# A change to a kernel

A Trainium2 kernel in raw Bass. Each change is traced through the code before it is run; then its result is given, and at the end why.

## The inputs

The reference program's inputs, by name, type and shape:

~~~text
x: float32 [16, 64, 512]
ctx_4096: float32 [16, 64, 512]
pos_BxS2: int32 [16, 64]
mask_BxSxS2_ik0: int32 [16, 64, 64]
mask_1x1xSxS2_ff0: float32 [1, 1, 64, 64]
g_xattn: float32 [2]
g_ffn: float32 [2]
L0_xattn_Wq: float32 [512, 4096]
L0_xattn_Wk: float32 [512, 1024]
L0_xattn_Wv: float32 [512, 1024]
L0_xattn_Wo: float32 [4096, 512]
L0_ffn_gate_w: float32 [16, 512]
L0_ffn_u: float32 [896, 512]
L0_ffn_g: float32 [896, 512]
L0_ffn_d: float32 [512, 896]
L1_xattn_Wq: float32 [4096, 512]
L1_xattn_Wk: float32 [1024, 512]
L1_xattn_Wv: float32 [1024, 512]
L1_xattn_Wo: float32 [512, 4096]
L1_xattn_q_norm_w: float32 [128]
L1_xattn_k_norm_w: float32 [128]
L1_ffn_A: float32 [4, 16, 512]
L1_ffn_B: float32 [4, 512, 16]
L1_ffn_Wr: float32 [4, 512]
~~~

## The kernel

This version passes the check below. Parts that the changes do not touch are left out, as marked.

~~~python
from contextlib import ExitStack
import concourse.bass as bass
import numpy as np
from concourse import mybir
P = 128
B, S, E = 16, 64, 512
T = B * S
NT = T // P
KC = E // P
H, G, D = 32, 8, 128
J = H // G
GB = 4
# ... lines 13 to 15 left out
PAIRS = NT // 2
# ... lines 17 to 47 left out
def build(nc, x, ctx_t, pos, mask0, mask1, gate_in, wq0, wq1, wk0, wk1, wv0, wv1, wo0, wo1, up_t, rglu_t, down_t,
# ... lines 49 to 62 left out
    with stack:
# ... lines 64 to 70 left out
        hT_hi, hT_lo = alloc(stack, ("hT_hi", [P, KC, T], FR), ("hT_lo", [P, KC, T], FR))
# ... lines 72 to 166 left out
        ln_signals = {"sd": 2, "rs": 2} | dict.fromkeys(("stats", "moments", "normed", "transposed", "hi", "lo"), NT)
        att = [Stage("att")]
        att.append(Stage("att", att[0], att_signals))
        lns = [Stage("ln")]
# ... lines 171 to 213 left out
        def ln_turn(pe, c, i):
            pe.wait_ge(*c("normed", i + 1))
            if i >= 2:
                pe.wait_ge(*c("lo", i - 1))
            for k in range(KC):
                last = nc.tensor.transpose(ps_h[i % 2][:, k * P:(k + 1) * P], ln_buf[:, i % 2, k * P:(k + 1) * P], ident[:, :])
            last.then_inc(c["transposed"], 1)
        def ln_high(act, c, i):
            act.wait_ge(*c("transposed", i + 1))
            nc.scalar.activation(hT_hi[:, :, i * P:(i + 1) * P], ps_h[i % 2].rearrange("p (k t) -> p k t", k=KC),
                                 ACT.Copy).then_inc(c["hi"], 1)
        def ln_low(dve, c, i):
            dve.wait_ge(*c("hi", i + 1))
            nc.vector.tensor_tensor(hT_lo[:, :, i * P:(i + 1) * P], ps_h[i % 2].rearrange("p (k t) -> p k t", k=KC),
                                    hT_hi[:, :, i * P:(i + 1) * P].bitcast(F32), ALU.subtract).then_inc(c["lo"], 1)
# ... lines 229 to 404 left out
        def kv_pe(pe):
# ... lines 406 to 409 left out
            for k in range(KC):
                parts = (("hi", "hi"), ("hi", "lo"), ("lo", "hi"))
                for ctx_part, w_part in parts:
# ... lines 413 to 415 left out
                    elif w_part == "lo":
# ... lines 417 to 428 left out
            for n in range(LATE):
# ... lines 430 to 432 left out
                for i in range(NT) if n else range(4, NT):
# ... lines 434 to 449 left out
                    if n == 4 and i < NT // 2:
                        ln_turn(pe, lns[0], 2 * i)
                        ln_turn(pe, lns[0], 2 * i + 1)
# ... lines 453 to 476 left out
        def kv_act(act):
# ... lines 478 to 492 left out
            for n in range(LATE):
# ... lines 494 to 500 left out
                for i in range(NT):
# ... lines 502 to 511 left out
                    if n == 4 and i < NT // 2:
                        ln_high(act, lns[0], 2 * i)
                        ln_high(act, lns[0], 2 * i + 1)
# ... lines 515 to 615 left out
        def second_first_scores(lay, g, h):
            return lay == 1 and isinstance(g, int) and (g, h) == (0, 1)
# ... lines 618 to 732 left out
        def att_pe(pe, lay, beside):
# ... lines 734 to 755 left out
            def square_sums(u, h):
                pe.wait_ge(*c("q_sq", 4 * u + 4))
                pe.wait_ge(*c("q_rot", 4 * u + 3))
                squares = q_sq.rearrange("p j (t c q) -> p c t j q", t=PAIRS, c=4)
                for k in range(4):
                    last = nc.tensor.matmul(sums_bank(h)[k * QB:(k + 1) * QB, :], ones[:, 0:QB], squares[:, k], start=True, stop=True)
                last.then_inc(c["ssq"], 1)
            def score(u, h, g):
                pe.wait_ge(*c("q_rot", 4 * u + 4))
                pe.wait_ge(*c(f"k_in{h}", 16 * (g + 1)))
                if not (isinstance(u, int) and u == 0):
                    pe.wait_ge(*c("s_turned", u))
                elif lay:
                    pe.wait_ge(*lns[2]("lo", NT))
                for t in range(PAIRS):
                    for par in range(2):
                        b = (2 * t + par) * S
                        last = nc.tensor.matmul(ps_s[par * S:(par + 1) * S, t * JS:(t + 1) * JS], kT[:, h, b:b + S], qT[:, h, :, b:b + S],
                                                start=True, stop=True)
                last.then_inc(c["scored"], 1)
            def values(u, h, g):
                pe.wait_ge(*c("p_hi", u + 1))
                pe.wait_ge(*c("p_lo", u + 1))
                pe.wait_ge(*c("v_in", 32 * (g + 1)))
                closing = isinstance(u, int) and u >= 2 * G - 2
                if isinstance(u, int) and u == 0:
                    if lay == 0:
                        pe.wait_ge(kv["v_lo"], 2 * NT * NB)
                    else:
                        pe.wait_ge(lora["a_mean"], 1)
                elif not closing:
                    pe.wait_ge(*c("y_added", 4 * u))
                for half in range(2):
                    if closing:
                        pe.wait_ge(*c("y_added", 4 * u - 2 + half if u < 2 * G - 1 else 4 * u - 3 + 2 * half))
                    for tt in range(2):
                        t = 2 * half + tt
                        cols = slice(t * JS, (t + 1) * JS)
                        for n, (v_part, p_part) in enumerate(((v_hi, p_hi), (v_hi, p_lo), (v_lo, p_hi))):
                            for par in range(2):
                                rows = slice(par * S, (par + 1) * S)
                                last = nc.tensor.matmul(ps_b[2 * half + par][:, tt * JS:(tt + 1) * JS], v_part[rows, h * PAIRS + t, :],
                                                        p_part[rows, cols], start=n == 0, stop=n == 2)
                                if tt == 1 and n == 2:
                                    last.then_inc(c["o_done"], 1)
            def project_out(u, h, g, t):
                if t % 2 == 0:
                    pe.wait_ge(*c("o_hi", 4 * u + t + 2))
                    pe.wait_ge(*c("o_lo", 4 * u + t + 2))
                if t == 0 and h == 0:
                    pe.wait_ge(*c("wo_hi", 4 * g + 4))
                    pe.wait_ge(*c("wo_lo", 4 * g + 4))
                for j in range(J):
                    hi, lo = wo_parts(lay, g, j)
                    last = three(out_bank(u, t)[:, :], o_hi[:, t, j, :], o_lo[:, t, j, :], hi, lo, j == 0, j == J - 1)
                last.then_inc(c["y_done"], 1)
            def step(g, h, do_project, do_score, do_finish, next_wq):
                us, up = 2 * g + h - 1, 2 * g + h - 2
                if before_closing(lay, g, h):
                    return
                if lay == 0 and isinstance(g, int) and (g, h) == (0, 0):
                    kv_late_tile(pe, 0)
                    kv_late_tile(pe, 1)
                    kv_keys_t(pe, NB - 1, NT - 1)
                    project(0, 0, 0)
                    project(0, 0, 1)
                    kv_late_tile(pe, 2)
                    project(0, 0, 2)
                    project(0, 0, 3)
                    kv_late_tile(pe, 3)
                    kv_late_tile(pe, 4)
                    return
                if first_scores(lay, g, h):
                    score(0, 0, 0)
                    project(0, 1, 0)
                    kv_late_tile(pe, 5)
                    project(0, 1, 1)
                    kv_late_tile(pe, 6)
                    kv_late_tile(pe, 7)
                    project(0, 1, 2)
                    project(0, 1, 3)
                    return
                if lay == 0 and isinstance(g, int) and (g, h) == (1, 0):
                    project(1, 0, 0)
                    project(1, 0, 1)
                    score(1, 1, 0)
                    values(0, 0, 0)
                    project(1, 0, 2)
                    project(1, 0, 3)
# ... lines 845 to 859 stand in the diff
                    project(g, h, 1)
                    if at_first:
                        ln_turn(pe, lns[2], PAIRS)
                        ln_turn(pe, lns[2], PAIRS + 1)
# ... lines 864 to 869 stand in the diff
                    project(g, h, 3)
# ... lines 871 to 877 stand in the diff
                pe.wait_ge(*lns[0]("lo", NT))
            else:
                pe.wait_ge(*lns[2]("lo", PAIRS))
            att_steps(pe, step)
            last = 2 * G - 1
            if lay:
                square_sums(last - 1, 0)
                score(last - 1, 0, G - 1)
                project(G - 1, 1, 0)
            else:
                project(G - 1, 1, 0)
                score(last - 1, 0, G - 1)
            project(G - 1, 1, 1)
            project(G - 1, 1, 2)
            values(last - 2, 1, G - 2)
            project(G - 1, 1, 3)
            project_out(last - 2, 1, G - 2, 0)
            if lay:
                square_sums(last, 1)
                score(last, 1, G - 1)
                project_out(last - 2, 1, G - 2, 1)
            else:
                project_out(last - 2, 1, G - 2, 1)
                score(last, 1, G - 1)
            project_out(last - 2, 1, G - 2, 2)
            for n in range(2):
                if n and lay:
                    lora_turn(pe, 0)
                values(last - 1 + n, n, G - 1)
                project_out(last - 2 + n, 1 - n, G - 2 + n, PAIRS - 1)
                for t in range(PAIRS if n else PAIRS - 1):
                    project_out(last - 1 + n, n, G - 1, t)
                    for i in LN_BESIDE[t] if n and lay == 0 else ():
                        ln_turn(pe, lns[1], i)
                    beside(n, t)
        def att_act(act, lay, beside):
            c = att[lay]
            def wo_high(g, j):
                act.wait_ge(*c("wo_in", 16 * (g + 1)))
                if not (isinstance(g, int) and g in (0, G - 1)):
                    act.wait_ge(*c("y_done", 8 * g))
                nc.scalar.activation(wo_parts(lay, g, j)[0], wo_raw[:, j, :], ACT.Copy).then_inc(c["wo_hi"], 1)
            def queries(u, h, j):
                act.wait_ge(*c("q_done", 4 * u + j + 1))
                if j == 0 and not (isinstance(u, int) and u == 0):
                    act.wait_ge(*c("ssq", u))
                bank = query_bank(lay, h, j)
                nc.scalar.activation(q_sq[:, j, :], bank[:, :], ACT.Square).then_inc(c["q_sq"], 1)
                nc.scalar.activation(qT[:, h, j, :], bank[:, :], ACT.Copy, scale=qk_w[:, 0:1]).then_inc(c["q_rot"], 1)
            def norms(u):
                act.wait_ge(*c("ssq_all", u + 1))
                if not (isinstance(u, int) and u == 0):
                    act.wait_ge(*c("s_scaled", u))
                nc.scalar.activation(r_q[:, :], r_s[:, :], ACT.Ln, bias=eps_rms[:, 0:1]).then_inc(c["r_ln"], 1)
                act.wait_ge(*c("r_ln", u + 1))
                nc.scalar.activation(r_q[:, :], r_q[:, :], ACT.Exp, bias=zero_b[:, 0:1], scale=-0.5).then_inc(c["r_q"], 1)
            def last_sums(u):
                act.wait_ge(*c("ssq_t", u + 1))
                sums_of = r_t.rearrange("p (n q) -> p n q", q=QB)
                for k in range(4):
                    for qh in range(2):
                        src = 2 * (k // 2) + qh
                        last = nc.scalar.activation(r_s[k * QB:(k + 1) * QB, qh * NQ // 2:(qh + 1) * NQ // 2],
                                                    sums_of[src * QB:(src + 1) * QB, :, 0], ACT.Copy)
                last.then_inc(c["ssq_all"], 1)
            def exponentials(u):
                act.wait_ge(*c("s_shifted", u + 1))
                nc.scalar.activation(p_sb[:, :], s_sb[:, :], ACT.Exp, bias=zero_b[:, 0:1],
                                     scale=1.0 if lay else Q_SCALE).then_inc(c["p_exp"], 1)
            def probs_high(u):
                act.wait_ge(*c("p_turned", u + 1))
                if not (isinstance(u, int) and u == 0):
                    act.wait_ge(*c("o_done", 4 * u))
                nc.scalar.activation(p_hi[:, :], pT[:, :], ACT.Copy).then_inc(c["p_hi"], 1)
            def out_high(u, n):
                half, par = divmod(n, 2)
                act.wait_ge(*c("o_done", 4 * u + n + 1))
                if isinstance(u, int) and u >= 2 * G - 2 and n == 2:
                    act.wait_ge(*c("y_done", 4 * u))
                nc.scalar.activation(o_hi[:, 2 * half:2 * half + 2, :, par * S:(par + 1) * S],
                                     ps_b[n].rearrange("p (t j q) -> p t j q", t=2, j=J), ACT.Copy).then_inc(c["o_hi"], 1)
            def output_copy(u, t):
                if t == 0:
                    act.wait_ge(*c("wo_lo", 4 * G))
                act.wait_ge(*c("y_done", 4 * u + t + 1))
                nc.scalar.activation(wo_raw[:, t, :], ps_b[t][:, :], ACT.Copy, scale=gates[:, 0:1]).then_inc(c["y_added"], 1)
            def step(g, h, do_project, do_score, do_finish, next_wq):
                uq, us, up = 2 * g + h, 2 * g + h - 1, 2 * g + h - 2
                if lay == 0 and isinstance(g, int) and (g, h) == (0, 0):
                    kv_values_hi(act, LATE, 0)
                    kv_values_hi(act, LATE, 1)
                    kv_stage_keys(act, NB - 1, NT - 1)
                    kv_values_hi(act, LATE, 2)
                    kv_values_hi(act, LATE, 3)
                    kv_values_hi(act, LATE, 4)
                    act.wait_ge(prep["gates_in"], 16)
                    nc.scalar.activation(gates[:, :], gates_in[:, :], ACT.Tanh, bias=zero_b[:, 0:1]).then_inc(prep["gates"], 1)
                    return
                if first_scores(lay, g, h):
                    kv_values_hi(act, LATE, 5)
                    exponentials(0)
                    att_wq_high(act, 0, 1, 0)
                    kv_values_hi(act, LATE, 6)
                    att_wq_high(act, 0, 1, 1)
                    kv_values_hi(act, LATE, 7)
                    att_wq_high(act, 0, 1, 2)
                    att_wq_high(act, 0, 1, 3)
                    probs_high(0)
                    for j in range(J):
                        wo_high(0, j)
                    return
# ... lines 989 to 997 stand in the diff
                    if second_first_scores(lay, g, h) and j == 2:
                        exponentials(us)
                    if j == 3 and do_finish:
                        for n in range(4):
                            out_high(up, n)
                        if before_closing(lay, g, h):
                            exponentials(us)
                    if do_project and lay:
                        if not (query_ahead and j == 0) and not (isinstance(g, int) and (g, h, j) == (1, 0, 0)):
# ... lines 1007 to 1016 stand in the diff
                    exponentials(us)
                if last_group(g, h):
                    for j in range(J):
                        wo_high(G - 1, j)
                if next_wq:
                    att_wq_high(act, lay, g + 1, 3)
                if last_step(lay, g, h):
                    last_sums(us + 1)
                    norms(us + 1)
                if lay == 0 and before_closing(lay, g, h):
                    output_copy(up, 0)
                    output_copy(up, 1)
                if do_score:
                    probs_high(us)
                if lay == 0 and before_closing(lay, g, h):
                    output_copy(up, 2)
                if second_first_scores(lay, g, h):
                    lora_mean_act(act)
                    queries(uq + 1, 0, 0)
            if lay:
                nc.scalar.preload_act_table_set("natural_log_exp_and_others")
                act.wait_ge(*c("qk_w", 1))
            att_steps(act, step)
            last = 2 * G - 1
            out_high(last - 1, 0)
            out_high(last - 1, 1)
            exponentials(last)
            out_high(last - 1, 2)
            out_high(last - 1, 3)
            beside(0, -1)
            probs_high(last)
            if lay == 0:
                nc.scalar.preload_act_table_set("sqrt_and_others")
            else:
                lora_x_act(act, 0)
            for n in range(4):
                out_high(last, n)
            beside(1, -1)
            if lay:
                return
            ln_sd(act, lns[1], 0)
            for t in range(PAIRS):
                for i in LN_BESIDE[t]:
                    ln_high(act, lns[1], i)
                beside(1, t)
        def att_pool(pool, lay):
            c = att[lay]
            def wo_low(g, j):
                pool.wait_ge(*c("wo_hi", 4 * g + j + 1))
                hi, lo = wo_parts(lay, g, j)
                nc.gpsimd.tensor_tensor(lo, wo_raw[:, j, :], hi.bitcast(F32), ALU.subtract).then_inc(c["wo_lo"], 1)
            def rotate(u, h, j):
                pool.wait_ge(*c("q_read", 4 * u + j + 1))
                if isinstance(u, int) and (u, j) == (0, 0):
                    pool.wait_ge(kv["k_spilled"], 16 * KEY_SPILLS[4])
                nc.gpsimd.tensor_tensor(qT[:, h, j, :], q_t1[:, j % 2, :], q_t2[:, j % 2, :], ALU.add).then_inc(c["q_rot"], 1)
            def step(g, h, do_project, do_score, do_finish, next_wq):
                uq, us = 2 * g + h, 2 * g + h - 1
                def added(j):
                    if do_project and lay == 0:
                        rotate(uq, h, j)
                def split(wo, wq):
                    for j in wo if do_finish and h == 0 and not (isinstance(g, int) and g == 1) else ():
                        wo_low(g - 1, j)
                    for j in wq if next_wq else ():
                        att_wq_low(pool, lay, g + 1, j)
                if first_scores(lay, g, h):
                    att_shift(pool, lay, us)
                    added(0)
                    split((), (0,))
                    att_normalise(pool, lay, us)
                    added(1)
                    split((), (1,))
                    added(2)
                    split((), (2,))
                    added(3)
                    split((), (3,))
                    return
                if second_first_scores(lay, g, h):
                    for j in range(J):
# ... lines 1097 to 1122 left out
                if do_score and lay:
# ... lines 1124 to 1130 left out
                if do_score and not before_closing(lay, g, h):
# ... lines 1132 to 1134 left out
                if do_score:
# ... lines 1136 to 1140 left out
                if do_score and not before_closing(lay, g, h):
# ... lines 1142 to 1152 left out
        def att_dve(dve, lay, beside):
# ... lines 1154 to 1171 left out
            def turn_sums(u, h):
                dve.wait_ge(*c("ssq", u + 1))
                nc.vector.transpose(r_t[:, :], sums_bank(h)[:, :]).then_inc(c["ssq_t"], 1)
                if isinstance(u, int) and u == 2 * G - 1:
                    return
                dve.wait_ge(*c("ssq_t", u + 1))
                if not (isinstance(u, int) and u == 0):
                    dve.wait_ge(*c("r_ln", u))
                sums_of = r_t.rearrange("p (n q) -> p n q", q=QB)
                for k in range(4):
                    for qh in range(2):
                        src = 2 * (k // 2) + qh
                        last = nc.vector.tensor_copy(r_s[k * QB:(k + 1) * QB, qh * NQ // 2:(qh + 1) * NQ // 2],
                                                     sums_of[src * QB:(src + 1) * QB, :, 0])
                last.then_inc(c["ssq_all"], 1)
            def scale_scores(u):
                dve.wait_ge(*c("r_q", u + 1))
                dve.wait_ge(*c("s_turned", u + 1))
                sc = s_sb.rearrange("p (n a k) -> p n a k", a=2, k=QB)
                factors = r_q.rearrange("p (a n) -> p n a", a=2).unsqueeze(3).to_broadcast([P, NQ // 2, 2, QB])
                nc.vector.tensor_tensor(sc, sc, factors, ALU.mult).then_inc(c["s_scaled"], 1)
            def with_other(dst, src, op):
                for k in range(4):
                    own, other = slice(k * QB, (k + 1) * QB), slice((k ^ 1) * QB, ((k ^ 1) + 1) * QB)
                    last = nc.vector.tensor_tensor(dst[own, :], src[own, :], src[other, :], op)
                return last
            def maxima(u):
                dve.wait_ge(*c("s_masked", u + 1))
                nc.vector.tensor_reduce(mx_a[:, :], s_sb.rearrange("p (n k) -> p n k", k=QB), AX, ALU.max).then_inc(c["mx_part"], 1)
                dve.wait_ge(*c("mx_part", u + 1))
                with_other(mx_c, mx_a, ALU.max).then_inc(c["s_max"], 1)
            def sums(u):
                dve.wait_ge(*c("p_exp", u + 1))
                nc.vector.tensor_reduce(sm_a[:, :], p_sb.rearrange("p (n k) -> p n k", k=QB), AX, ALU.add).then_inc(c["sm_part"], 1)
                dve.wait_ge(*c("sm_part", u + 1))
                with_other(sm_c, sm_a, ALU.add).then_inc(c["sm_all"], 1)
                dve.wait_ge(*c("sm_all", u + 1))
                nc.vector.reciprocal(p_rec[:, :], sm_c[:, :]).then_inc(c["p_rec"], 1)
            def turn_probs(u):
                dve.wait_ge(*c("p_normed", u + 1))
                if lay == 0 and isinstance(u, int) and u == 0:
                    dve.wait_ge(kv["v_late"], LATE_SPILLS)
                nc.vector.transpose(pT[:, :], p_sb[:, :]).then_inc(c["p_turned"], 1)
            def out_low(u, n):
                half, par = divmod(n, 2)
                dve.wait_ge(*c("o_hi", 4 * u + n + 1))
                part = (slice(None), slice(2 * half, 2 * half + 2), slice(None), slice(par * S, (par + 1) * S))
                nc.vector.tensor_tensor(o_lo[part], ps_b[n].rearrange("p (t j q) -> p t j q", t=2, j=J),
                                        o_hi[part].bitcast(F32), ALU.subtract).then_inc(c["o_lo"], 1)
            def add_output(u, h, t):
                n = 4 * u + t
                dve.wait_ge(*c("y_done", n + 1))
                if not (isinstance(u, int) and u == 0):
                    dve.wait_ge(*c("y_added", 4 * u if not (isinstance(u, int) and u == 2 * G - 2) else 4 * u - 4))
                i = h * PAIRS + t
                if lay == 0 and isinstance(u, int) and u == 2 * G - 1 and t < PAIRS - 1:
                    dve.wait_ge(c["x_part"], t + 1)
                nc.vector.scalar_tensor_tensor(x_sb[:, i, :], out_bank(u, t)[:, :], gates[:, lay:lay + 1], x_sb[:, i, :],
                                               ALU.mult, ALU.add).then_inc(c["y_added"], 1)
            def step(g, h, do_project, do_score, do_finish, next_wq):
                uq, us, up = 2 * g + h, 2 * g + h - 1, 2 * g + h - 2
                if before_closing(lay, g, h):
                    return
                def rotated(j):
                    if do_project and lay == 0:
                        rotate(uq, h, j)
                def end(t):
                    if do_finish:
                        add_output(up, h, t)
                if first_scores(lay, g, h):
                    turn_scores(us, 1 - h)
                    maxima(us)
                    rotated(0)
                    kv_values_lo(dve, LATE, 5)
                    sums(us)
                    rotated(1)
                    kv_values_lo(dve, LATE, 6)
                    kv_values_lo(dve, LATE, 7)
                    rotated(2)
                    rotated(3)
                    turn_probs(us)
                    return
                if second_first_scores(lay, g, h):
                    turn_sums(us, 1 - h)
                    turn_scores(us, 1 - h)
                    scale_scores(us)
                    dve.wait_ge(*c("mask_in", 16))
                    att_mask(dve, lay, us, 1 - h)
                    maxima(us)
                    att_shift(dve, lay, us)
# ... lines 1262 to 1268 stand in the diff
                    kv_values_lo(dve, LATE, 0)
                    kv_values_lo(dve, LATE, 1)
                    rotated(0)
                    rotated(1)
                    kv_values_lo(dve, LATE, 2)
                    rotated(2)
                    rotated(3)
                    kv_values_lo(dve, LATE, 3)
                    kv_values_lo(dve, LATE, 4)
                    return
                if lay == 0 and isinstance(g, int) and (g, h) == (1, 0):
                    rotated(0)
                    att_probs_low(dve, lay, up)
                    rotated(1)
                    turn_scores(us, 1 - h)
                    out_low(up, 0)
                    out_low(up, 1)
                    maxima(us)
                    rotated(2)
                    out_low(up, 2)
                    out_low(up, 3)
                    rotated(3)
                    end(0)
                    sums(us)
                    end(1)
                    end(2)
                    turn_probs(us)
                    end(3)
# ... lines 1297 to 1303 stand in the diff
                        scale_scores(us)
                rotated(1)
                rotated(2)
                if do_finish:
                    out_low(up, 0)
                    out_low(up, 1)
                if do_score:
                    maxima(us)
                if do_finish:
                    out_low(up, 2)
                    out_low(up, 3)
                rotated(3)
                end(0)
                if do_score:
                    sums(us)
                end(1)
                end(2)
                if do_score:
                    turn_probs(us)
                end(3)
            if lay:
                dve.wait_ge(*c("qk_in", 16))
                nc.vector.tensor_tensor(qk_w[:, :], qk_in[:, 0:1], qk_in[:, 1:2], ALU.mult).then_inc(c["qk_w"], 1)
                ln_stat(dve, lns[2], NT - 1, lambda i: (moe["x_added"], i + 1))
                ln_rs(dve, lns[2], 1)
                ln_second(dve, lns[2])
            att_steps(dve, step)
            last, ln = 2 * G - 1, lns[2 * lay + 1]
            added = lambda i: c("y_added", 2 * (G - 1) * PAIRS + i + 1)
            if lay:
                turn_sums(last - 1, 0)
                turn_scores(last - 1, 0)
                scale_scores(last - 1)
            else:
                rotate(last, 1, 0)
                turn_scores(last - 1, 0)
                rotate(last, 1, 1)
            maxima(last - 1)
            out_low(last - 2, 0)
            out_low(last - 2, 1)
            if lay == 0:
                rotate(last, 1, 2)
                rotate(last, 1, 3)
                sums(last - 1)
            out_low(last - 2, 2)
            out_low(last - 2, 3)
            if lay:
                sums(last - 1)
            if lay:
                add_output(last - 2, 1, 0)
                turn_sums(last, 1)
            turn_probs(last - 1)
            turn_scores(last, 1)
            if lay:
                scale_scores(last)
            att_probs_low(dve, lay, last - 1)
            if lay:
                add_output(last - 2, 1, 1)
                att_mask(dve, lay, last, 1)
                add_output(last - 2, 1, 2)
            else:
                att_mask(dve, lay, last, 1)
            maxima(last)
            att_shift(dve, lay, last)
            out_low(last - 1, 0)
            out_low(last - 1, 1)
            sums(last)
            out_low(last - 1, 2)
            out_low(last - 1, 3)
            att_normalise(dve, lay, last)
            turn_probs(last)
            add_output(last - 1, 0, 0)
            add_output(last - 1, 0, 1)
            att_probs_low(dve, lay, last)
            add_output(last - 2, 1, 3)
            add_output(last - 1, 0, 2)
            ln_stat(dve, ln, 0, added)
            ln_stat(dve, ln, 1, added)
            out_low(last, 0)
            out_low(last, 1)
# ... lines 1384 to 1424 left out
        def split_parts(m):
            w, n = splits[m]
            raw, hi, lo = {"g": (g_raw, gT_hi, gT_lo), "u": (u_raw, uT_hi, uT_lo), "d": (d_raw, dT_hi, dT_lo)}[w]
            if w == "d":
                return raw[:, n, :], hi[:, n, :], lo[:, n, :]
# ... lines 1430 to 1432 left out
            return raw[:, :, own], hi[:, :, own], lo[:, :, own]
        def split_high(act, m):
# ... lines 1435 to 1445 left out
            raw, hi, lo = split_parts(m)
            nc.scalar.activation(hi, raw, ACT.Copy).then_inc(moe["w_hi"], 1)
        def split_low(pool, m):
            pool.wait_ge(moe["w_hi"], m + 1)
            raw, hi, lo = split_parts(m)
            nc.gpsimd.tensor_tensor(lo, raw, hi.bitcast(F32), ALU.subtract).then_inc(moe["w_lo"], 1)
# ... lines 1452 to 1458 left out
        def moe_pe(pe):
            c = moe
            def up(i, r, half, between=None):
                if i > 0:
                    pe.wait_ge(c["gu"], 2 * i + half - 1)
                if half == 0:
                    pe.wait_ge(*lns[1]("lo", i + 1))
                for bank, hi, lo, name in ((ps_q[half], gT_hi, gT_lo, "g_done"), (ps_b[half], uT_hi, uT_lo, "u_done")):
# ... lines 1467 to 1473 left out
                    for k in range(KC):
                        tok = slice(i * P, (i + 1) * P)
                        last = three(bank[:, 0:cols.stop - cols.start], hT_hi[:, k, tok], hT_lo[:, k, tok], hi[:, k, cols], lo[:, k, cols], k == 0, k == KC - 1)
# ... lines 1477 to 1483 left out
            def hidden_t(i):
                pe.wait_ge(c["hid"], 2 * i + 2)
                if i == 0:
                    pe.wait_ge(*lns[1]("lo", NT))
# ... lines 1488 to 1507 left out
            def turns(i):
                ln_turn(pe, lns[1], i)
                ln_turn(pe, lns[1], i + 1)
# ... lines 1511 to 1525 left out
            def first_turns():
                pe.wait_ge(c["hdT_lo"], 2 * (NT - 1))
                ln_turn(pe, lns[2], 0)
                ln_turn(pe, lns[2], 1)
            def last_hidden_t():
                pe.wait_ge(*lns[2]("lo", PAIRS))
                hidden_t(NT - 1)
            up(NT - 1, 1, 1, first_turns)
            ln_turn(pe, lns[2], 2)
            ln_turn(pe, lns[2], 3)
            down(NT - 2, 0, last_hidden_t)
            down(NT - 1, 1)
        def moe_act(act):
# ... lines 1539 to 1572 left out
            ln_high(act, lns[1], PAIRS)
            ln_high(act, lns[1], PAIRS + 1)
# ... lines 1575 to 1577 left out
            ln_high(act, lns[1], PAIRS + 2)
            ln_high(act, lns[1], PAIRS + 3)
# ... lines 1580 to 1590 left out
            for i in range(PAIRS):
                ln_high(act, lns[2], i)
# ... lines 1593 to 1622 left out
        def moe_dve(dve):
# ... lines 1624 to 1645 left out
            def hidden_lo(i):
                for b, (n0, n1) in enumerate(((0, 4), (4, FT))):
                    dve.wait_ge(c["hdT_hi"], 2 * i + b + 1)
                    hi, lo = hdT_hi[:, n0:n1, :], hdT_lo[:, n0:n1, :]
                    if isinstance(i, int) and i == NT - 1:
                        hi, lo = last_hidden(hT_hi, n0, n1), last_hidden(hT_lo, n0, n1)
                    nc.vector.tensor_tensor(lo, ps_h[b][:, 0:(n1 - n0) * P].rearrange("p (n t) -> p n t", t=P),
# ... lines 1653 to 1951 left out
~~~

## The check

Each version is built for the chip and then run in the instruction-level simulator with its race detector on. The run must end, and the outputs must be finite and agree with the reference within bounds. A version can fail by a data race, a semaphore race, a deadlock, NaN or inf, wrong values, a read of memory that it has not written, or a refusal by the build. The simulator fills memory that was never written with NaN and refuses most reads of bytes that still belong to an earlier tile.

## Change 1, to the kernel above

~~~diff
--- before.py
+++ after.py
@@ -845,15 +845,18 @@
                     for t in range(PAIRS):
                         project_out(0, 0, 0, t)
                     return
-                if second_first_scores(lay, g, h):
-                    ln_turn(pe, lns[2], PAIRS + 3)
-                if do_score and lay:
-                    if not (isinstance(g, int) and (g, h) == (1, 0)):
-                        square_sums(us, 1 - h)
+                opening = lay and isinstance(g, int) and (g, h) in ((0, 1), (1, 0))
+                if do_score and lay and not opening:
+                    square_sums(us, 1 - h)
                     score(us, 1 - h, g if h else g - 1)
                 at_first = lay and isinstance(g, int) and (g, h) == (0, 0)
+                if second_first_scores(lay, g, h):
+                    pe.wait_ge(*lns[2]("lo", NT))
                 if do_project:
                     project(g, h, 0)
+                if opening:
+                    square_sums(us, 1 - h)
+                    score(us, 1 - h, g if h else g - 1)
                 if do_score and lay == 0:
                     score(us, 1 - h, g if h else g - 1)
                 if do_project:
@@ -864,6 +867,7 @@
                     project(g, h, 2)
                     if at_first:
                         ln_turn(pe, lns[2], PAIRS + 2)
+                        ln_turn(pe, lns[2], PAIRS + 3)
                 if do_finish:
                     values(up, h, g - 1)
                 if do_project:
@@ -871,7 +875,6 @@
                 for t in range(PAIRS):
                     if second_first_scores(lay, g, h) and t == 1:
                         lora_mean_pe(pe)
-                        square_sums(us + 1, 1)
                     if do_finish:
                         project_out(up, h, g - 1, t)
             if lay == 0:
@@ -989,9 +992,9 @@
                 if do_finish and h == 0 and not (isinstance(g, int) and g == 1):
                     for j in range(J):
                         wo_high(g - 1, j)
-                query_ahead = do_score and do_project and lay and h == 0 and not (isinstance(g, int) and g == 1)
+                query_ahead = do_score and do_project and lay and (h == 0 or second_first_scores(lay, g, h)) and not (isinstance(g, int) and g == 1)
                 if query_ahead:
-                    queries(uq, 0, 0)
+                    queries(uq, h, 0)
                 if do_score and lay:
                     norms(us)
                 for j in range(J):
@@ -1007,10 +1010,9 @@
                             queries(uq, h, j)
                         if isinstance(g, int) and (g, h) == (0, 0):
                             wo_high(0, j)
-                        if isinstance(g, int) and (g, h) == (0, 0) and j in (1, 2, 3):
-                            ln_high(act, lns[2], PAIRS + (0, 0, 2, 3)[j])
-                            if j == 1:
-                                ln_high(act, lns[2], PAIRS + 1)
+                        if isinstance(g, int) and (g, h) == (0, 0) and j in (1, 2):
+                            ln_high(act, lns[2], PAIRS + 2 * j - 2)
+                            ln_high(act, lns[2], PAIRS + 2 * j - 1)
                     if next_wq and j < 3:
                         att_wq_high(act, lay, g + 1, j)
                 if do_score and not (before_closing(lay, g, h) or second_first_scores(lay, g, h)):
@@ -1262,7 +1264,6 @@
                     sums(us)
                     att_normalise(dve, lay, us)
                     turn_probs(us)
-                    turn_sums(us + 1, h)
                     att_probs_low(dve, lay, us)
                     return
                 if lay == 0 and isinstance(g, int) and (g, h) == (0, 0):
@@ -1297,7 +1298,7 @@
                     return
                 rotated(0)
                 if do_score:
-                    if lay and not (isinstance(g, int) and (g, h) == (1, 0)):
+                    if lay:
                         turn_sums(us, 1 - h)
                     turn_scores(us, 1 - h)
                     if lay:
~~~

### Trace

1. The hunks, in the diff's order.
 - PE `step`, opening: `ln_turn(..., PAIRS + 3)` leaves step (0,1). For layer 1, `opening` holds at (0,1) and (1,0), where `square_sums` and `score` move behind `project(g, h, 0)`. A wait on `lns[2]` `lo` ≥ `NT` (8) is added. Touched: `ps_h`, `ps_s`, `sums_bank`, `query_bank`, `ssq`, `scored`, `q_done`.
 - PE at (0,0): `ln_turn` of tile 7 follows tile 6. Touched: `ps_h[1]`, `transposed`.
 - PE: `square_sums(us + 1, 1)` leaves the tail of (0,1).
 - ACT: `query_ahead` also holds at (0,1), with `queries(uq, h, 0)`. Touched: `q_sq`, `qT`, `q_rot`.
 - ACT at (0,0): `ln_high` runs in pairs after j = 1 and j = 2.
 - DVE: `turn_sums(us + 1, h)` leaves (0,1).
 - DVE: the (1,0) exception on `turn_sums` is dropped. Touched: `r_t`, `r_s`, `ssq_t`, `ssq_all`.

2. Counts. With P = 128 and T = 1024, `NT` = 8 and `PAIRS` = 4. For ACT at (0,0), `PAIRS + 2 * j - 2` gives 4 and 5 at j = 1, then 6 and 7 at j = 2. PE turns 4 and 5 before `project(0,0,2)`, then 6 and 7 before `project(0,0,3)`. Together with tiles 0 to 3 from `moe_pe`, each tile is turned and copied once, in order. The constant `"transposed", "hi", "lo"` = `NT` is still met.

3. Can the earlier turn of tile 7 block? `ln_turn(7)` waits `normed` 8 and `lo` 6. `lo` 6 is the subtraction of tile 5, which needs `hi` 6, and ACT gives that after j = 1. ACT reaches j = 1 from `q_done` 2, which PE gave before turn 4. At j = 2 ACT needs `q_done` 3, which precedes turns 6 and 7. It then needs `transposed` 7 and 8, both issued before `project(0,0,3)`. The DVE work comes from `ln_second`, placed before `att_steps`. Its body is left out, but its printed partners depend on no later projection. No cycle appears.

4. Does turn 7 overwrite something? `ps_h[1]` last held tile 5, and `lo` 6 closes its read by DVE; that subtraction itself followed ACT's `hi` 6. The SBUF target `hT_hi[:, :, 896:1024]` may still hold the MoE's last hidden tile, since `last_hidden(hT_hi, ...)` aliases part of it. Its PE readers in `down(NT - 1, 1)` precede the transposes in program order. The Trainium skill states that matmuls start and complete in program order, so `transposed` 8 follows those reads. The query half reads tiles 0 to 3 at h = 0, as the entry wait `lo` ≥ `PAIRS` indicates. This place closes.

5. Who now protects `project(0,1,0)`, which needs tiles 4 to 7? Before, `score(0,0,0)` stood ahead of it and waited `lo` 8. Moving `score` would lose that. The added `pe.wait_ge(*lns[2]("lo", NT))` stands directly ahead of the projection. `lo` 8 follows `hi` 8 through `ln_low`'s wait, so both parts are written.

6. Does `project(0,1,0)` collide with the later `square_sums(0,0)`? The bodies of `query_bank`, `sums_bank` and `project` are left out. The printed wait `q_rot` 4u+3 means that the sums bank needs the query of j = 2 to be read, not j = 3. Both helpers take `h`. Two alternating query banks fit this: the sums of half h land in the bank of its j = 2, and the first projection of the other half goes to the other bank. Under that layout u = 0 uses A, B, A, B with sums in A, and u = 1 starts in B. The swap then puts two results in different banks. This is inference; nothing printed contradicts it.

7. A further question follows: does the projection of j = 0 wait for the reader of j = 3 itself? `score(us)` waits `q_rot` 4u+4 and formerly preceded it. At (0,1) that value is 4, and ACT issues the fourth `q_rot` in (0,0). If `project` has no wait of its own, bank B could be overwritten while ACT reads it. The wait `lo` 8 need not cover this, because ACT issues `ln_high` of tile 7 at j = 2, ahead of the queries of j = 3. At (1,0) the same question arises with `q_rot` 8. The lines of `project` are left out, so no fault can be asserted; this remains the open risk.

8. ACT at (0,1): `queries(1,1,0)` waits `q_done` 5 and `ssq` 1. PE gives `q_done` 5, then `square_sums(0,0)` from `q_sq` 4 and `q_rot` 3, both from step (0,0). Then `norms(0)` waits `ssq_all` 1; DVE's `turn_sums(0,0)` supplies it from `ssq` 1. `q_sq[:, 0]` is overwritten only after `ssq` 1, so its PE reads are complete. The loop skips j = 0 by `not (query_ahead and j == 0)`, so `q_sq` still rises by four for each u.

9. The moved sums of u = 1. ACT ends (0,1) with `queries(2,0,0)`, needing `q_done` 9 and `ssq` 2. PE at (1,0) issues `project(1,0,0)`, then `square_sums(1,1)`, which waits `q_sq` 8 and `q_rot` 7. Those come from ACT's j loop in (0,1), ahead of the blocked instruction. The high parts of the weights for g = 1 come from the `att_wq_high` calls up to `att_wq_high(..., 3)`, which also precede it. So `q_done` 9, then `ssq` 2, arrive and ACT continues. `probs_high(0)` also precedes it, so DVE's `att_probs_low(0)` is not held by it.

10. DVE at (1,0): `turn_sums(1,1)` waits `ssq` 2, its own `ssq_t` 2, and `r_ln` 1 from `norms(0)`. ACT's `norms(1)` then waits `ssq_all` 2. No later PE result is needed for these. `score(1,1,0)` waits `q_rot` 8 and `s_turned` 1, both from step (0,1). Each u still has exactly one `square_sums` and one `turn_sums`; the closing section keeps u = 14 and 15.

11. Can `qT[:, 0]` be overwritten too early by `queries(2,0,0)`? Its reader is `score(0,0,0)`. `ssq` 2 comes from a PE matmul issued after that score, and PE order makes the score complete. The q half 1 written by `queries(1,1,0)` is a different slice. Removing `square_sums` behind `lora_mean_pe` removes no wait for lora: `values(0, ...)` still waits `a_mean` 1.

12. Forecast. Nothing printed yields a cycle, a wrong count or an early read. The riskiest new access is `project(0,1,0)` ahead of `square_sums` and `score`. Its operands are closed by the added `lo` ≥ `NT`; its bank depends on the unprinted `project`. If that fails, a PSUM race would come first. A pass is the more probable result.

Verdict before the run: it passes the check (chance of passing: 77 in 100).

### Result

The version passed the check. It also gave the right result on a Trainium2 chip.

## Why change 1 passed

A near version failed with a data race:

~~~text
RaceCondition: Single-core race (core 0)
READ(hT_lo) without proper synchronization with prior op WRITE(hT_lo) which is DVE instruction #884, but this READ is only synchronized with DVE instructions through #883.
Prior Instruction I-8019 : DVE TensorTensor wait:S[ln_hi]>=23 out=[dt.float32r@hT_lo_set+768:[[4096, 128], [1024, 4], [1, 128]]] in=[dt.float32@ps_s_set:[[1024, 128], [1, 512]], dt.float32@hT_hi_set+768:[[4096, 128], [1024, 4], [1, 128]]] op=AluOpType.subtract  update:S[ln_lo]++1
[cut]
~~~

From that version to this one:

~~~diff
--- before.py
+++ after.py
@@ -851,4 +851,6 @@
                     score(us, 1 - h, g if h else g - 1)
                 at_first = lay and isinstance(g, int) and (g, h) == (0, 0)
+                if second_first_scores(lay, g, h):
+                    pe.wait_ge(*lns[2]("lo", NT))
                 if do_project:
                     project(g, h, 0)
@@ -1263,5 +1265,4 @@
                     att_normalise(dve, lay, us)
                     turn_probs(us)
-                    turn_sums(us + 1, h)
                     att_probs_low(dve, lay, us)
                     return
@@ -1298,5 +1299,5 @@
                 rotated(0)
                 if do_score:
-                    if lay and not (isinstance(g, int) and (g, h) == (1, 0)):
+                    if lay:
                         turn_sums(us, 1 - h)
                     turn_scores(us, 1 - h)
~~~

The place most easily broken is `project(g, h, 0)` at (0,1) of layer 1. That projection needs tiles 4 to 7 (of 128 tokens each) of `hT_hi` and `hT_lo`, although the body of `project` is not printed. Before the change, `score(0, 0, 0)` stood ahead of it and carried `pe.wait_ge(*lns[2]("lo", NT))`. Change 1 moves the score behind the projection, so the added wait of the same form, directly before `project(g, h, 0)`, takes over that protection.

The near version lacks only that wait in this place. Its message names the DVE write with output offset 768, which is 6 × 128, hence tile 6. The wait `S[ln_hi]>=23` agrees: two earlier stages of 8 plus 7. The reader is known to be synchronized only through #883, one instruction short of #884. That fits `ln_turn(7)`, whose wait `c("lo", i - 1)` is `lo` 6 and covers tile 5. The reader is cut off; it is likely a matmul of `project(0, 1, 0)`.

With `lo` at 8, tiles 6 and 7 are both written, and `hi` follows through `ln_low`'s wait on `hi`. The message reports the missing synchronization, and the deciding rule is in the Trainium skill's architecture page: engines run in parallel and synchronize only through semaphores. The other differing lines move one `turn_sums` to (1,0), where its `ssq` is now produced; they do not order `hT_lo`.

The trace in hindsight. The forecast was right. Step 5 decided it: it asked who protects `project(0,1,0)` and closed on the added wait, the line whose absence the near version's run reports. Steps 6 and 7 rested on left-out bodies of `project`, `query_bank` and `sums_bank`; the bank layout in step 6 was inferred. Step 4 relied on the unprinted projection reading only tiles 0 to 3 at h = 0, and step 3 on the unprinted body of `ln_second`. The simulator pass settles the open doubt of step 7 for the checker: no race was reported on those banks. The chip run gave the right result, without showing which unprinted line orders the banks.

To carry over. When a consumer is moved ahead of an instruction that carried its wait, check that the wait moves too and that its count covers every tile read; the wait inside the last `ln_turn` covers only the tiles up to the one two places earlier.
